# A change to a kernel

A Trainium2 kernel in raw Bass. Each change is traced through the code before it is run; then its result is given, and at the end why.

## The inputs

From the reference program:

~~~python
kernel_name = 'mk_macaron_d4_jaxref_r8_67c879'
~~~

The reference program's inputs, by name, type and shape:

~~~text
L0_attn_x: float32 [4, 512, 128]
L0_attn_Wc_down: float32 [128, 64]
L0_attn_Wq_up: float32 [64, 128]
L0_attn_Wkv_up: float32 [64, 16]
L0_attn_Wc_proj: float32 [128, 128]
L0_ffn_Wg: float32 [128, 8]
L0_ffn_bg: float32 [8]
L0_ffn_We: float32 [8, 128, 128]
L0_ffn_be: float32 [8, 128]
L1_attn_Wq: float32 [128, 128]
L1_attn_bq: float32 [128]
L1_attn_Wk: float32 [128, 128]
L1_attn_bk: float32 [128]
L1_attn_Wv: float32 [128, 128]
L1_attn_bv: float32 [128]
L1_attn_Wo: float32 [128, 128]
L1_attn_bo: float32 [128]
L1_ffn_W_r: float32 [128, 128]
L1_ffn_W_k: float32 [128, 128]
L1_ffn_W_v: float32 [128, 128]
L1_ffn_mu_r: float32 [128]
L1_ffn_mu_k: float32 [128]
L2_attn_Wq: float32 [128, 128]
L2_attn_bq: float32 [128]
L2_attn_Wk: float32 [128, 128]
L2_attn_bk: float32 [128]
L2_attn_Wv: float32 [128, 128]
L2_attn_bv: float32 [128]
L2_attn_Wf: float32 [16, 128]
L2_attn_bf: float32 [16]
L2_attn_Wo: float32 [128, 128]
L2_attn_bo: float32 [128]
L2_ffn_w_gate: int32 [384, 128]
L2_ffn_w_up: int32 [384, 128]
L2_ffn_w_down: int32 [128, 384]
L3_attn_time_decay: float32 [128]
L3_attn_time_first: float32 [128]
L3_attn_time_mix_k: float32 [128]
L3_attn_time_mix_v: float32 [128]
L3_attn_time_mix_r: float32 [128]
L3_attn_Wk: float32 [128, 128]
L3_attn_Wv: float32 [128, 128]
L3_attn_Wr: float32 [128, 128]
L3_attn_Wo: float32 [128, 128]
L3_ffn_Wqkv: float32 [6, 128, 3072]
L3_ffn_q_scale: float32 [6, 64]
L3_ffn_k_scale: float32 [6, 64]
L3_ffn_Wo: float32 [6, 1024, 128]
L3_ffn_ln_g: float32 [6, 128]
L3_ffn_ln_b: float32 [6, 128]
L3_ffn_W1: float32 [6, 128, 682]
L3_ffn_b1: float32 [6, 682]
L3_ffn_W2: float32 [6, 341, 128]
L3_ffn_b2: float32 [6, 128]
~~~

## The kernel

This version passes the check below. Parts that the changes do not touch are left out, as marked.

~~~python
from collections import namedtuple
from contextlib import ExitStack
import concourse.bass as bass
from concourse import mybir
F32 = mybir.dt.float32
BF16 = mybir.dt.bfloat16
I32 = mybir.dt.int32
ALU = mybir.AluOpType
ACT = mybir.ActivationFunctionType
AX = mybir.AxisListType
P = 128
NB, T = 4, 512
TILES = T // P
# ... lines 14 to 18 left out
DEPTH, LHEADS, LD, WIN = 6, 16, 64, 32
PAIRS = LHEADS // 2
INNER = LHEADS * LD
WPT = P // WIN
DI = 341
DIB = [(0, 128), (128, 128), (256, DI - 256)]
# ... lines 25 to 31 stand in the diff
        def sb(name, shape, dt=F32):
            return ctx.enter_context(nc.sbuf_tensor(name, shape, dt))
        psum = ctx.enter_context(nc.psum_tensor("psum", [P, 8 * 512], F32))
        def bank(i):
            return psum[:, i * 512:(i + 1) * 512]
# ... lines 37 to 40 left out
        kept = {n: sb("w_" + n, list(d[n].shape), d[n].dtype) for n in fixed if n not in passing}
# ... lines 42 to 45 left out
        layered = [n for n in d if n.startswith("deep_")]
        deep_kept = [{n: sb(f"{n}_{h}", list(d[n].shape[1:])) for n in layered} for h in range(2)]
        deep_w = [namedtuple("Layer", [n[5:] for n in layered])(*deep_kept[h].values()) for h in range(2)]
        x = sb("x", [P, NB * T])
        z = sb("z", [P, NB * T])
        eps = sb("eps", [P, 1])
        xc = sb("xc", [P, T])
        xc_sq = sb("xc_sq", [P, T])
        std = sb("std", [P, TILES])
        rstd = sb("rstd", [P, TILES])
        xn = sb("xn", [P, 1 + T])
        xn_now, xn_prev = xn[:, 1:1 + T], xn[:, 0:T]
# ... lines 58 to 64 stand in the diff
        gate_w = sb("gate_w", [P, HID])
        up_w = sb("up_w", [P, HID])
        down_w = sb("down_w", [P, HBLK, P])
        arena = sb("arena", [P, ARENA])
        top = [0]
        def new(*shape):
            size = 1
            for s in shape:
                size *= s
            a = arena[:, top[0]:top[0] + size]
            top[0] += size
            assert top[0] <= ARENA, top[0]
            if len(shape) == 2:
                a = a.rearrange("p (a b) -> p a b", b=shape[1])
            elif len(shape) == 3:
                a = a.rearrange("p (a b c) -> p a b c", b=shape[1], c=shape[2])
            return a
        raw = {n: new(*d[n].shape[1:]).bitcast(d[n].dtype) for n in passing}
        def apart(eng):
            eng.sem_inc(g.waits_passed, 1)
        def sems(names):
            names = names.split()
            return namedtuple("Semaphores", names)(*[ctx.enter_context(nc.semaphore(n)) for n in names])
        def link(eng, counter, base):
            n = [0]
            def step(ins):
                n[0] += 1
                ins.then_inc(counter, 1)
                eng.wait_ge(counter, base + n[0])
            return step, n
        g = sems("waits_passed weights_loaded x_loaded pads_zeroed weights_scaled unit_done stored")
# ... lines 96 to 126 stand in the diff
        CM_STEPS = 2
        def chan_pe(pe, u, n, k, b):
            pe.wait_ge(g.unit_done, u)
            ln_pe(pe, n, x[:, unit(b)])
# ... lines 131 to 141 left out
        def chan_dve(dve, u, n, k, b):
            ln_dve(dve, n, x[:, unit(b)], xn_now)
            step, steps = link(dve, cm.cm_step, CM_STEPS * k)
            dve.wait_ge(ln.ln_normed, n + 1)
            step(nc.vector.tensor_tensor(cm_d, xn_now, xn_prev, ALU.subtract))
            for mu, dst in ((w.cm_mu_r, cm_r), (w.cm_mu_k, cm_k)):
                nc.vector.scalar_tensor_tensor(dst, cm_d, mu[:, 0:1], xn_prev, ALU.mult, ALU.add).then_inc(cm.cm_mixed, 1)
# ... lines 149 to 153 left out
            nc.vector.scalar_tensor_tensor(x[:, unit(b)], cm_out, 0.5, x[:, unit(b)], ALU.mult, ALU.add).then_inc(g.unit_done, 1)
            dve.wait_ge(g.unit_done, u + 1)
            assert steps[0] == CM_STEPS
        sw = sems("sw_gate_ready sw_up_ready sw_silu_done sw_gated sw_down_ready")
        top[0] = 0
        sw_silu, sw_h = new(HBLK, T), new(HBLK, T)
        SW_UP = [3, 5, 6]
        def swiglu_pe(pe, u, n, k, b):
            pe.wait_ge(g.unit_done, u)
            ln_pe(pe, n, x[:, unit(b)])
            pe.wait_ge(ln.ln_normed, n + 1)
# ... lines 165 to 176 left out
        def swiglu_dve(dve, u, n, k, b):
# ... lines 178 to 183 left out
            nc.vector.scalar_tensor_tensor(x[:, unit(b)], bank(7), 0.5, x[:, unit(b)], ALU.mult, ALU.add).then_inc(g.unit_done, 1)
            dve.wait_ge(g.unit_done, u + 1)
        mo = sems("moe_logits_ready moe_step moe_shifted moe_exped moe_gates_ready moe_gates_turned moe_gates_kept "
                  "moe_experts_ready moe_weighted moe_summed moe_out_ready")
        top[0] = 0
# ... lines 189 to 193 left out
        MOE_STEPS = 14
# ... lines 195 to 198 left out
        def moe_pe(pe, u, n, k, b):
            pe.wait_ge(g.unit_done, u)
            ln_pe(pe, n, x[:, unit(b)])
            pe.wait_ge(ln.ln_normed, n + 1)
# ... lines 203 to 230 left out
        def moe_act(act, u, n, k, b):
# ... lines 232 to 235 left out
            nc.scalar.activation(gatesT[0:EXPERTS, :], bank(6)[0:EXPERTS, :], ACT.Copy).then_inc(mo.moe_gates_kept, 1)
        def moe_dve(dve, u, n, k, b):
            ln_dve(dve, n, x[:, unit(b)], xn_now)
            step, steps = link(dve, mo.moe_step, MOE_STEPS * k)
# ... lines 240 to 252 left out
            nc.vector.tensor_tensor(lo2, lo, over(m1, G), ALU.subtract).then_inc(mo.moe_shifted, 1)
# ... lines 254 to 260 left out
            nc.vector.tensor_reduce(gsum, ex, AX.X, ALU.add).then_inc(mo2.moe_gsum, 1)
            dve.wait_ge(mo2.moe_gsum, k + 1)
            nc.vector.reciprocal(ginv, gsum).then_inc(mo2.moe_ginv, 1)
# ... lines 264 to 266 left out
            for t in range(TILES):
# ... lines 268 to 274 left out
                nc.vector.tensor_reduce(moe_acc[:, t % 2, :], moe_prod.rearrange("p e o -> p o e"), AX.X,
                                        ALU.add).then_inc(mo.moe_summed, 1)
                dve.wait_ge(mo.moe_summed, TILES * k + t + 1)
            dve.wait_ge(mo.moe_out_ready, TILES * k + TILES)
            nc.vector.scalar_tensor_tensor(x[:, unit(b)], bank(7), 0.5, x[:, unit(b)], ALU.mult, ALU.add).then_inc(g.unit_done, 1)
            dve.wait_ge(g.unit_done, u + 1)
        mo2 = sems("moe_gsum moe_ginv")
        da = sems("da_latent_ready da_latent_kept da_q_ready da_k_ready da_v_ready da_qb_kept da_kb_kept da_rot_ready "
                  "da_roped da_step da_q_kept da_kt_kept da_v_kept da_vm_kept da_scores_ready da_max_kept "
                  "da_max_turned da_max_copied da_st_ready da_probs_ready da_pv_done da_inv_kept da_y_ready da_out_ready")
        top[0] = 0
# ... lines 286 to 293 left out
        def dense_pe(pe, u, n, k, b, causal, other):
            A = TILES * PERQ
            pe.wait_ge(g.unit_done, u)
            ln_pe(pe, n, x[:, unit(b)])
            pe.wait_ge(ln.ln_normed, n + 1)
            if causal:
                nc.tensor.matmul(bank(0)[0:64, :], w.mqa_down[:, :], xn_now, start=True, stop=True).then_inc(da.da_latent_ready, 1)
                pe.wait_ge(da.da_latent_kept, (k - other) + 1)
                src, wq, wk, wv = da_lat[0:64, :], w.mqa_q, w.mqa_k, w.mqa_v
            else:
                src, wq, wk, wv = xn_now, w.ra_wq, w.ra_wk, w.ra_wv
            nc.tensor.matmul(bank(1), wq[:, :], src, start=True, stop=True).then_inc(da.da_q_ready, 1)
            nc.tensor.matmul(bank(2), wk[:, :], src, start=True, stop=True).then_inc(da.da_k_ready, 1)
# ... lines 307 to 367 left out
        def dense_act(act, u, n, k, b, causal, other):
            A = TILES * PERQ
            ln_act(act, n)
            if causal:
                act.wait_ge(da.da_latent_ready, (k - other) + 1)
                nc.scalar.activation(da_lat[0:64, :], bank(0)[0:64, :], ACT.Copy).then_inc(da.da_latent_kept, 1)
                act.wait_ge(da.da_q_ready, k + 1)
                nc.scalar.activation(da_qT, bank(1), ACT.Copy, scale=HD8 ** -0.5).then_inc(da.da_q_kept, 1)
            else:
                act.wait_ge(da.da_q_ready, k + 1)
                nc.scalar.activation(da_qT, bank(1), ACT.Identity, bias=w.ra_bq[:, :]).then_inc(da.da_qb_kept, 1)
                act.wait_ge(da.da_k_ready, k + 1)
                nc.scalar.activation(da_kb, bank(2), ACT.Identity, bias=w.ra_bk[:, :]).then_inc(da.da_kb_kept, 1)
            act.wait_ge(da.da_max_turned, k + 1)
            nc.scalar.activation(da_nm, bank(0), ACT.Copy).then_inc(da.da_max_copied, 1)
# ... lines 383 to 389 left out
        def dense_dve(dve, u, n, k, b, causal, other):
# ... lines 391 to 399 left out
            else:
# ... lines 401 to 403 left out
                nc.vector.tensor_tensor(da_V, bank(3).rearrange("p (t c) -> p t c", c=P),
                                        under(w.ra_bv[:, :], [P, TILES, P]), ALU.add).then_inc(da.da_v_kept, 1)
                for m, (kept, src, dst) in enumerate(((da.da_qb_kept, da_qT, da_qT), (da.da_kb_kept, da_kb, da_kT))):
                    dve.wait_ge(kept, kk + 1)
                    nc.vector.tensor_tensor(da_t1, src, cos, ALU.mult).then_inc(da.da_step, 1)
# ... lines 409 to 411 left out
                    if m == 0:
                        nc.vector.tensor_tensor(da_t1, da_t1, da_t2, ALU.add).then_inc(da.da_roped, 1)
                        dve.wait_ge(da.da_roped, 2 * kk + 1)
                        nc.vector.tensor_scalar(dst, da_t1, HD8 ** -0.5, None, ALU.mult).then_inc(da.da_q_kept, 1)
                        dve.wait_ge(da.da_q_kept, k + 1)
                    else:
                        nc.vector.tensor_tensor(dst, da_t1, da_t2, ALU.add).then_inc(da.da_roped, 1)
# ... lines 419 to 434 left out
            nc.vector.reciprocal(da_inv, bank(7)).then_inc(da.da_inv_kept, 1)
# ... lines 436 to 442 left out
            last.then_inc(g.unit_done, 1)
            dve.wait_ge(g.unit_done, u + 1)
        fo = sems("fo_proj_ready fo_kept fo_floor fo_exped fo_ready fo_step fo_prod fo_sum_ready fo_y_ready fo_out_ready")
        top[0] = 0
# ... lines 447 to 455 left out
        def forget_in_pe(pe, u, n, k, b):
            pe.wait_ge(g.unit_done, u)
            ln_pe(pe, n, x[:, unit(b)])
            pe.wait_ge(ln.ln_normed, n + 1)
            for i, wt in enumerate((w.fo_wq, w.fo_wk, w.fo_wv, w.fo_wf)):
                nc.tensor.matmul(bank(i), wt[:, :], xn_now, start=True, stop=True).then_inc(fo.fo_proj_ready, 1)
        def forget_in_act(act, u, n, k, b):
            ln_act(act, n)
            for i, bias in enumerate((w.fo_bq, w.fo_bk)):
                act.wait_ge(fo.fo_proj_ready, 4 * k + i + 1)
                nc.scalar.activation(fo_b[:, i, :], bank(i), ACT.Identity, bias=bias[:, :]).then_inc(fo.fo_kept, 1)
            act.wait_ge(fo.fo_proj_ready, 4 * k + 3)
            nc.scalar.activation(fo_v[:, unit(b)], bank(2), ACT.Identity, bias=w.fo_bv[:, :]).then_inc(fo.fo_ready, 1)
# ... lines 469 to 471 left out
            nc.scalar.activation(fo_f[:, unit(b)], bank(3), ACT.Sigmoid, bias=w.fo_bf[:, :]).then_inc(fo.fo_ready, 1)
        def forget_in_dve(dve, u, n, k, b):
# ... lines 474 to 477 left out
            for i in range(2):
                nc.vector.scalar_tensor_tensor(fo_phi[i][:, unit(b)], fo_b[:, i, :], 0.0, fo_e[:, i, :], ALU.max,
                                               ALU.add).then_inc(fo2.fo_phi_ready, 1)
            dve.wait_ge(fo2.fo_phi_ready, 2 * k + 2)
            dve.wait_ge(fo.fo_ready, 2 * k + 2)
            nc.vector.tensor_copy(fo_w[:, 0:1], fo_f[:, 0:1]).then_inc(g.unit_done, 1)
            dve.wait_ge(g.unit_done, u + 1)
        fo2 = sems("fo_phi_ready")
# ... lines 486 to 494 left out
        fo2b = sems("fo_used")
        def forget_out_dve(dve, u):
            step, steps = link(dve, fo.fo_step, 0)
            def at(a, s):
                return a[:, s * T:(s + 1) * T]
            for i, (s, r) in enumerate(FO_PAIRS):
# ... lines 501 to 506 left out
                else:
# ... lines 508 to 515 left out
                    step(nc.vector.tensor_tensor(fo_num, fo_num, fo_t, ALU.add))
                if r == 0:
                    step(nc.vector.tensor_scalar(fo_den, fo_den, 1e-6, None, ALU.add))
                    step(nc.vector.reciprocal(fo_t, fo_den))
                    nc.vector.tensor_tensor(fo_y, fo_num, fo_t, ALU.mult).then_inc(fo.fo_y_ready, 1)
                    dve.wait_ge(fo.fo_out_ready, s + 1)
                    nc.vector.scalar_tensor_tensor(at(x, s), bank(2), w.fo_bo[:, 0:1], at(x, s), ALU.add,
                                                   ALU.add).then_inc(g.unit_done, 1)
                    dve.wait_ge(g.unit_done, u + s + 1)
        tm = sems("tm_step tm_mixed tm_k_ready tm_v_ready tm_r_ready tm_ek_kept tm_sr_kept tm_scanned tm_y_ready tm_out_ready")
# ... lines 526 to 532 stand in the diff
            for i, (wt, ready) in enumerate(((w.tm_wk, tm.tm_k_ready), (w.tm_wv, tm.tm_v_ready), (w.tm_wr, tm.tm_r_ready))):
                pe.wait_ge(tm.tm_mixed, 3 * k + i + 1)
                nc.tensor.matmul(bank(i), wt[:, :], tm_in[:, i, :], start=True, stop=True).then_inc(ready, 1)
            pe.wait_ge(tm.tm_y_ready, k + 1)
            nc.tensor.matmul(bank(3), w.tm_wo[:, :], tm_y, start=True, stop=True).then_inc(tm.tm_out_ready, 1)
        def time_act(act, u, n, k, b):
            ln_act(act, n)
# ... lines 540 to 543 left out
        def time_dve(dve, u, n, k, b):
            ln_dve(dve, n, x[:, unit(b)], xn_now)
            step, steps = link(dve, tm.tm_step, TM_STEPS * k)
            dve.wait_ge(ln.ln_normed, n + 1)
            step(nc.vector.tensor_tensor(tm_d, xn_now, xn_prev, ALU.subtract))
            for i, mu in enumerate((w.tm_mk, w.tm_mv, w.tm_mr)):
                nc.vector.scalar_tensor_tensor(tm_in[:, i, :], tm_d, mu[:, 0:1], xn_prev, ALU.mult, ALU.add).then_inc(tm.tm_mixed, 1)
# ... lines 551 to 556 stand in the diff
            dve.wait_ge(tm.tm_scanned, 2 * k + 2)
            nc.vector.scalar_tensor_tensor(tm_num, tm_ekv, eu[:, 0:1], state[:, 0, 0:T], ALU.mult, ALU.add).then_inc(tm2.tm_num_ready, 1)
            step(nc.vector.scalar_tensor_tensor(tm_den, tm_ek, eu[:, 0:1], state[:, 1, 0:T], ALU.mult, ALU.add))
            step(nc.vector.reciprocal(tm_inv, tm_den))
            dve.wait_ge(tm2.tm_num_ready, k + 1)
            step(nc.vector.tensor_tensor(tm_num, tm_num, tm_inv, ALU.mult))
            dve.wait_ge(tm.tm_sr_kept, k + 1)
            nc.vector.tensor_tensor(tm_y, tm_num, tm_sr, ALU.mult).then_inc(tm.tm_y_ready, 1)
            dve.wait_ge(tm.tm_out_ready, k + 1)
            step(nc.vector.tensor_copy(tm_d, bank(3)))
            nc.vector.tensor_tensor(x[:, unit(b)], tm_d, x[:, unit(b)], ALU.add).then_inc(g.unit_done, 1)
# ... lines 568 to 574 stand in the diff
                  "deep_attn_added deep_affine deep_ln_ready deep_gate_ready deep_a_ready deep_gelu_done deep_hidden_ready "
                  "deep_ffn_ready")
# ... lines 577 to 585 stand in the diff
        roped = new(2 * LHEADS, LD)
        turned = new(2 * LHEADS, LD)
        phase_end = top[0]
        top[0] = phase_start
        probs = new(PAIRS, 2, 2 * WIN)
        probsT = new(2, T)
        oT = new(PAIRS, T)
# ... lines 593 to 610 stand in the diff
                        pe.wait_ge(de.deep_rope_parts, 4 * (TILES * k + t))
                    for c in range(4):
                        last = nc.tensor.matmul(bank(c), xs[:, WIN + t * P:WIN + (t + 1) * P], wqkv[:, c * 512:(c + 1) * 512],
                                                start=True, stop=True)
                    last.then_inc(de.deep_qk_ready, 1)
# ... lines 616 to 639 stand in the diff
                if t < TILES:
                    if t >= 2:
                        pe.wait_ge(de.deep_masked, 2 * (TILES * k + t - 1))
                    apart(pe)
                    for pair in range(PAIRS):
                        for j in range(WPT):
                            for r in range(2):
                                r64, wi = slice(64 * r, 64 * r + 64), WPT * t + j
                                last = nc.tensor.matmul(bank(2 * (t % 2) + r)[32 * j:32 * j + 32, pair * 64:pair * 64 + 64],
# ... lines 649 to 654 stand in the diff
                    for half in range(2):
                        if m >= 1:
                            pe.wait_ge(de.deep_probs_kept, 2 * (TILES * k + m - 1) + half + 1)
# ... lines 658 to 661 left out
                    for half in range(2):
# ... lines 663 to 665 left out
                        apart(pe)
                        for c in range(4):
                            pair = 4 * half + c
                            for j in range(WPT):
                                for r in range(2):
                                    r64 = slice(64 * r, 64 * r + 64)
                                    col = c * P + j * WIN
                                    last = nc.tensor.matmul(bank(6 + half)[r64, col:col + WIN],
                                                            V[r64, WPT * m + j, pair * 64:pair * 64 + 64],
                                                            probsT[r64, half, col:col + WIN], start=True, stop=True)
# ... lines 676 to 697 stand in the diff
                    if t >= 1:
                        act.wait_ge(de2.deep_sq_summed, TILES * k + t)
                    for s in range(2):
# ... lines 701 to 721 stand in the diff
                for half in range(2):
                    act.wait_ge(de.deep_probs_turned, 2 * (TILES * k + t) + half + 1)
                    if t >= 1:
                        act.wait_ge(de.deep_pv_done, 2 * (TILES * k + t - 1) + half + 1)
                    nc.scalar.activation(probsT[:, half, :], bank(4 + half), ACT.Copy).then_inc(de.deep_probs_kept, 1)
                for half in range(2):
# ... lines 728 to 748 stand in the diff
            dve.wait_ge(de.deep_tabs_ready, k + 1)
            qk = psum[:, 0:2048].rearrange("p (s h d) -> p s h d", s=2, d=LD)
            for t in range(TILES):
                i = TILES * k + t
                dve.wait_ge(de.deep_qk_squared, 2 * i + 2)
                nc.vector.tensor_reduce(h_sum, qk_sq, AX.X, ALU.add).then_inc(de2.deep_sq_summed, 1)
# ... lines 755 to 758 left out
                for s in range(2):
                    hs = slice(LHEADS * s, LHEADS * (s + 1))
                    shape = [P, LHEADS, LD]
                    nc.vector.tensor_tensor(roped[:, hs, :], qk[:, s], under(tabs[:, 2 * s, t, :], shape),
                                            ALU.mult).then_inc(de.deep_rope_parts, 1)
                    swapped = qk[:, s].rearrange("p h (a e) -> p h a e", a=2)[:, :, ::-1, :]
                    sin = tabs[:, 2 * s + 1, t, :].rearrange("p (o a e) -> p o a e", o=1, a=2).broadcast_to([P, LHEADS, 2, LD // 2])
                    nc.vector.tensor_tensor(turned[:, hs, :].rearrange("p h (a e) -> p h a e", a=2), swapped, sin,
                                            ALU.mult).then_inc(de.deep_rope_parts, 1)
# ... lines 768 to 777 stand in the diff
                i = TILES * k + t
                mask = w.win_mask[:, 1 if t else 0, :]
                dve.wait_ge(de.deep_scores_ready, i + 1)
                if t >= 1:
                    dve.wait_ge(de.deep_probs_turned, 2 * i)
                for r in range(2):
                    nc.vector.tensor_tensor(probs[:, :, r, :], bank(2 * (t % 2) + r).rearrange("p (a c) -> p a c", c=64),
                                            under(mask, [P, PAIRS, 2 * WIN]), ALU.add).then_inc(de.deep_masked, 1)
# ... lines 786 to 788 left out
                nc.vector.tensor_tensor(flat, flat, over(row_max, R), ALU.subtract).then_inc(de.deep_less_max, 1)
                dve.wait_ge(de.deep_exped, i + 1)
                nc.vector.tensor_reduce(row_sum, flat, AX.X, ALU.add).then_inc(de.deep_row_sum, 1)
                dve.wait_ge(de.deep_row_sum, i + 1)
# ... lines 793 to 814 stand in the diff
            plan.append((kind, units, norms, seen.get(same, 0), seen.get(same, 0) - seen.get("only " + kind, 0)))
            if kind == "deep":
                units, norms, many = units + NB + DEPTH * NB + 1, norms + NB + DEPTH * NB, DEPTH * NB
            elif kind == "forget":
                units, norms, many = units + 2 * NB, norms + NB, NB
            else:
                units, norms, many = units + NB, norms + NB, NB
            seen[same] = seen.get(same, 0) + many
            seen["only " + kind] = seen.get("only " + kind, 0) + many
        last_unit = units
        n_fixed = len(fixed)
        block = ctx.enter_context(nc.Block())
# ... lines 827 to 838 stand in the diff
                sp.dma_start(x[:, b * T:(b + 1) * T], d["x"][:, b * T:(b + 1) * T]).then_inc(g.x_loaded, 16)
            for name in fixed:
                dst = raw[name] if name in raw else kept[name]
                sp.dma_start(dst[tuple(slice(None) for _ in dst.shape)], d[name]).then_inc(g.weights_loaded, 16)
            calls = 0
            for kind, u, n, k, other in plan:
                if kind != "deep":
                    continue
                with sp.Fori(0, DEPTH // 2) as i:
                    for h in range(2):
                        free = u + NB + i * (2 * NB) + (h - 1) * NB
                        sp.wait_ge(g.unit_done, free)
                        for name in layered:
                            dst = deep_kept[h][name]
                            src = d[name][bass.ds(i * 2 + h, 1)]
                            if len(src.shape) == 3:
                                src = src.rearrange("l p a -> p (l a)")
                            else:
                                src = src.rearrange("l p a b -> p (l a) b")
                            sp.dma_start(dst[tuple(slice(None) for _ in dst.shape)], src).then_inc(deep_loaded[h], 16)
                calls += 1
# ... lines 860 to 877 stand in the diff
            eng.wait_ge(g.pads_zeroed, PADS)
        @block.tensor
        def _(pe):
            ready(pe)
            pe.wait_ge(g.weights_scaled, 5)
            call = 0
            for kind, u, n, k, other in plan:
                if kind == "moe":
                    per_unit(pe, moe_pe, u, n, k)
                elif kind == "chan":
                    per_unit(pe, chan_pe, u, n, k)
                elif kind == "swiglu":
                    per_unit(pe, swiglu_pe, u, n, k)
                elif kind in ("mqa", "rope"):
                    per_unit(pe, dense_pe, u, n, k, kind == "mqa", other)
                elif kind == "time":
                    per_unit(pe, time_pe, u, n, k)
                elif kind == "forget":
                    per_unit(pe, forget_in_pe, u, n, k)
                    forget_out_pe(pe, u + NB)
                elif kind == "deep":
# ... lines 899 to 908 stand in the diff
            ready(act)
            nc.scalar.activation(eu[:, :], w.tm_first[:, :], ACT.Exp).then_inc(tm3.tm_const, 1)
            nc.scalar.activation(ew[:, :], w.tm_decay[:, :], ACT.Exp).then_inc(tm3.tm_const, 1)
            act.wait_ge(tm3.tm_const, 2)
            nc.scalar.activation(ew[:, :], ew[:, :], ACT.Exp, scale=-1.0).then_inc(tm3.tm_const, 1)
            call = 0
            for kind, u, n, k, other in plan:
                if kind == "moe":
                    per_unit(act, moe_act, u, n, k)
                elif kind == "chan":
                    per_unit(act, chan_act, u, n, k)
                elif kind == "swiglu":
                    per_unit(act, swiglu_act, u, n, k)
                elif kind in ("mqa", "rope"):
                    per_unit(act, dense_act, u, n, k, kind == "mqa", other)
                elif kind == "time":
                    per_unit(act, time_act, u, n, k)
                elif kind == "forget":
                    per_unit(act, forget_in_act, u, n, k)
# ... lines 928 to 937 stand in the diff
            ready(dve)
            for src, dst in ((raw["sw_gate"], gate_w), (raw["sw_up"], up_w), (raw["sw_down"], down_w)):
                whole = tuple(slice(None) for _ in dst.shape)
                done = g.unit_done if dst is down_w else g.weights_scaled
                nc.vector.tensor_scalar(dst[whole], src[whole], 1.0 / 127.0, None, ALU.mult).then_inc(done, 1)
# ... lines 943 to 945 left out
            dve.wait_ge(tm3.tm_const, 3)
            call = 0
            for kind, u, n, k, other in plan:
# ... lines 949 to 954 left out
                elif kind in ("mqa", "rope"):
                    per_unit(dve, dense_dve, u, n, k, kind == "mqa", other)
                elif kind == "time":
                    per_unit(dve, time_dve, u, n, k)
                elif kind == "forget":
                    per_unit(dve, forget_in_dve, u, n, k)
                    forget_out_dve(dve, u + NB)
                elif kind == "deep":
                    with dve.Fori(0, NB) as b:
# ... lines 964 to 973 stand in the diff
def constants(np):
    f = np.float32
    p = np.arange(P)
    c = {"ident": np.eye(P, dtype=f), "avg": np.full((P, P), 1.0 / P, f)}
# ... lines 978 to 1009 left out
def laid_out(np, v):
# ... lines 1011 to 1043 left out
    w2 = np.zeros((DEPTH, 3 * P, P), v["L3_ffn_W2"].dtype)
# ... lines 1045 to 1070 left out
~~~

## The check

Each version is built for the chip and then run in the instruction-level simulator with its race detector on. The run must end, and the outputs must be finite and agree with the reference within bounds. A version can fail by a data race, a semaphore race, a deadlock, NaN or inf, wrong values, a read of memory that it has not written, or a refusal by the build. The simulator fills memory that was never written with NaN and refuses most reads of bytes that still belong to an earlier tile.

## Change 1, to the kernel above

~~~diff
--- before.py
+++ after.py
@@ -25,7 +25,7 @@
 LN_EPS = 1e-5
 NORM_FLOOR = 1e-24
 FAR = 1e30
-ARENA = 20000
+ARENA = 21200
 SUBLAYERS = ["moe", "mqa", "moe", "chan", "rope", "chan", "swiglu", "forget", "swiglu", "deep", "time", "deep"]
 def program(nc, d, out, sublayers):
     with ExitStack() as ctx:
@@ -58,7 +58,6 @@
         xs = sb("xs", [P, WIN + T])
         xs_now = xs[:, WIN:WIN + T]
         mx = sb("mx", [P, TILES, P])
-        state = sb("state", [P, 2, 1 + T])
         deep_kT = sb("deep_kT", [P, PAIRS, WIN + T])
         ew = sb("ew", [P, 1])
         eu = sb("eu", [P, 1])
@@ -96,31 +95,47 @@
         ln = sems("ln_mean_ready ln_centred ln_squared ln_var_ready ln_std_ready ln_rstd_ready ln_rstd_spread ln_normed")
         def unit(b):
             return bass.ds(b * T, T)
-        def ln_pe(pe, n, src):
-            nc.tensor.matmul(bank(4), w.avg[:, :], src, start=True, stop=True).then_inc(ln.ln_mean_ready, 1)
+        def ln_pe_mean(pe, n, src, a):
+            nc.tensor.matmul(bank(a), w.avg[:, :], src, start=True, stop=True).then_inc(ln.ln_mean_ready, 1)
+        def ln_pe_var(pe, n, v):
             pe.wait_ge(ln.ln_squared, n + 1)
             for t in range(TILES):
-                last = nc.tensor.matmul(bank(5)[:, t:t + 1], xc_sq[:, t * P:(t + 1) * P], w.avg[:, 0:1],
+                last = nc.tensor.matmul(bank(v)[:, t:t + 1], xc_sq[:, t * P:(t + 1) * P], w.avg[:, 0:1],
                                         start=True, stop=True)
             last.then_inc(ln.ln_var_ready, 1)
+        def ln_pe_spread(pe, n, a):
             pe.wait_ge(ln.ln_rstd_ready, n + 1)
             for t in range(TILES):
-                last = nc.tensor.matmul(bank(4)[:, t * P:(t + 1) * P], rstd[:, t:t + 1].broadcast_to([P, P]),
+                last = nc.tensor.matmul(bank(a)[:, t * P:(t + 1) * P], rstd[:, t:t + 1].broadcast_to([P, P]),
                                         w.ident[:, :], start=True, stop=True)
             last.then_inc(ln.ln_rstd_spread, 1)
-        def ln_act(act, n):
+        def ln_pe(pe, n, src):
+            ln_pe_mean(pe, n, src, 4)
+            ln_pe_var(pe, n, 5)
+            ln_pe_spread(pe, n, 4)
+        def ln_act_square(act, n):
             act.wait_ge(ln.ln_centred, n + 1)
             nc.scalar.activation(xc_sq[:, :], xc[:, :], ACT.Square).then_inc(ln.ln_squared, 1)
+        def ln_act_std(act, n, v):
             act.wait_ge(ln.ln_var_ready, n + 1)
-            nc.scalar.activation(std[:, :], bank(5)[:, 0:TILES], ACT.Sqrt, bias=eps[:, :]).then_inc(ln.ln_std_ready, 1)
-        def ln_dve(dve, n, src, dst):
+            nc.scalar.activation(std[:, :], bank(v)[:, 0:TILES], ACT.Sqrt, bias=eps[:, :]).then_inc(ln.ln_std_ready, 1)
+        def ln_act(act, n):
+            ln_act_square(act, n)
+            ln_act_std(act, n, 5)
+        def ln_dve_centre(dve, n, src, a):
             dve.wait_ge(ln.ln_mean_ready, n + 1)
-            nc.vector.tensor_tensor(xc[:, :], src, bank(4), ALU.subtract).then_inc(ln.ln_centred, 1)
+            nc.vector.tensor_tensor(xc[:, :], src, bank(a), ALU.subtract).then_inc(ln.ln_centred, 1)
+        def ln_dve_rstd(dve, n):
             dve.wait_ge(ln.ln_std_ready, n + 1)
             nc.vector.reciprocal(rstd[:, :], std[:, :]).then_inc(ln.ln_rstd_ready, 1)
+        def ln_dve_scale(dve, n, dst, a):
             dve.wait_ge(ln.ln_rstd_spread, n + 1)
             dve.wait_ge(ln.ln_centred, n + 1)
-            nc.vector.tensor_tensor(dst, xc[:, :], bank(4), ALU.mult).then_inc(ln.ln_normed, 1)
+            nc.vector.tensor_tensor(dst, xc[:, :], bank(a), ALU.mult).then_inc(ln.ln_normed, 1)
+        def ln_dve(dve, n, src, dst):
+            ln_dve_centre(dve, n, src, 4)
+            ln_dve_rstd(dve, n)
+            ln_dve_scale(dve, n, dst, 4)
         cm = sems("cm_step cm_mixed cm_r_ready cm_k_ready cm_r_done cm_relu_done cm_squared cm_v_ready")
         top[0] = 0
         cm_d, cm_r, cm_k, cm_gate, cm_relu, cm_sq, cm_out = (new(T) for _ in range(7))
@@ -526,7 +541,8 @@
         top[0] = 0
         tm_d, tm_in, tm_ek, tm_ekv, tm_sr = new(T), new(3, T), new(T), new(T), new(T)
         tm_num, tm_den, tm_inv, tm_y = new(T), new(T), new(T), new(T)
-        TM_STEPS = 6
+        state = new(2, 1 + T)
+        TM_STEPS = 7
         def time_pe(pe, u, n, k, b):
             pe.wait_ge(g.unit_done, u)
             ln_pe(pe, n, x[:, unit(b)])
@@ -551,6 +567,7 @@
             dve.wait_ge(tm.tm_ek_kept, k + 1)
             dve.wait_ge(tm.tm_v_ready, k + 1)
             step(nc.vector.tensor_tensor(tm_ekv, bank(1), tm_ek, ALU.mult))
+            step(nc.vector.memset(state[:, :, 0:1], 0.0))
             for i, src in enumerate((tm_ekv, tm_ek)):
                 nc.vector.tensor_tensor_scan(state[:, i, 1:1 + T], ew[:, 0:1].broadcast_to([P, T]), src, 0.0, ALU.mult,
                                              ALU.add).then_inc(tm.tm_scanned, 1)
@@ -568,7 +585,7 @@
             dve.wait_ge(g.unit_done, u + 1)
             assert steps[0] == TM_STEPS
         tm2 = sems("tm_num_ready")
-        de = sems("deep_loaded_even deep_loaded_odd deep_tabs_ready deep_shifted deep_qk_ready deep_qk_squared deep_rope_parts deep_step "
+        de = sems("deep_loaded_even deep_loaded_odd deep_tabs_ready deep_shifted deep_ffn_shifted deep_qk_ready deep_qk_squared deep_rope_parts deep_recip "
                   "deep_std_ready deep_summed deep_roped deep_turned deep_turn_kept deep_v_ready deep_v_kept "
                   "deep_scores_ready deep_masked deep_max deep_less_max deep_exped deep_row_sum deep_row_inv "
                   "deep_probs_ready deep_probs_turned deep_probs_kept deep_pv_done deep_o_kept deep_attn_ready "
@@ -577,9 +594,7 @@
         deep_loaded = (de.deep_loaded_even, de.deep_loaded_odd)
         top[0] = 0
         tabs = new(4, TILES, LD)
-        qT_start = top[0]
         qT = new(PAIRS, T)
-        V_start = top[0]
         V = new(T // WIN, T)
         phase_start = top[0]
         qk_sq = new(2 * LHEADS, LD)
@@ -593,18 +608,97 @@
         top[0] = max(top[0], phase_end)
         h_sum, h_clamped, h_std, h_inv = (new(2 * LHEADS) for _ in range(4))
         row_max, row_sum, row_inv = (new(LHEADS) for _ in range(3))
-        attention_end = top[0]
-        top[0] = qT_start
-        dn = new(T)
-        gelu, hidden = new(3, T), new(3, T)
-        assert top[0] <= V_start
-        top[0] = attention_end
+        hidden = new(3, T)
+        xf = xn[:, 0:T]
+        dn = xc[:, :]
+        gelu = xc_sq[:, :]
         H2 = [P, 2 * LHEADS, LD]
-        def deep_pe(pe, u, n, k, b, h):
+        def deep_ffn_pe(pe, piece, f):
+            if f is None:
+                return
+            u, n, k, b, h = f
+            W = deep_w[h]
+            if piece == "mean":
+                pe.wait_ge(de.deep_ffn_shifted, 2 * k + 2)
+                ln_pe_mean(pe, n, xf, 6)
+            elif piece == "var":
+                ln_pe_var(pe, n, 7)
+            elif piece == "spread":
+                ln_pe_spread(pe, n, 6)
+            elif piece == "down":
+                pe.wait_ge(de.deep_gelu_done, 3 * k + 3)
+                for j, (c0, m) in enumerate(DIB):
+                    pe.wait_ge(de.deep_hidden_ready, 3 * k + j + 1)
+                    last = nc.tensor.matmul(bank(6), W.w2[0:m, j, :], hidden[0:m, j, :], start=(j == 0), stop=(j == 2))
+                last.then_inc(de.deep_ffn_ready, 1)
+            else:
+                j = piece
+                c0, m = DIB[j]
+                if j == 0:
+                    pe.wait_ge(de.deep_ln_ready, k + 1)
+                else:
+                    pe.wait_ge(de.deep_gelu_done, 3 * k + j)
+                nc.tensor.matmul(bank(6)[0:m, :], W.w1[:, DI + c0:DI + c0 + m], dn, start=True, stop=True).then_inc(de.deep_gate_ready, 1)
+                if j > 0:
+                    pe.wait_ge(de.deep_hidden_ready, 3 * k + j)
+                nc.tensor.matmul(bank(7)[0:m, :], W.w1[:, c0:c0 + m], dn, start=True, stop=True).then_inc(de.deep_a_ready, 1)
+        def deep_ffn_act(act, piece, f):
+            if f is None:
+                return
+            u, n, k, b, h = f
+            W = deep_w[h]
+            if piece == "square":
+                ln_act_square(act, n)
+            elif piece == "std":
+                ln_act_std(act, n, 7)
+            elif piece == "affine":
+                act.wait_ge(ln.ln_normed, n + 1)
+                nc.scalar.activation(dn, dn, ACT.Identity, bias=W.vec[:, 1:2], scale=W.vec[:, 0:1]).then_inc(de.deep_ln_ready, 1)
+            else:
+                j = piece
+                c0, m = DIB[j]
+                act.wait_ge(de.deep_gate_ready, 3 * k + j + 1)
+                if j > 0:
+                    act.wait_ge(de.deep_hidden_ready, 3 * k + j)
+                nc.scalar.activation(gelu[0:m, :], bank(6)[0:m, :], ACT.Gelu, bias=W.vec[0:m, 6 + j:7 + j]).then_inc(de.deep_gelu_done, 1)
+        def deep_ffn_dve(dve, piece, f):
+            if f is None:
+                return
+            u, n, k, b, h = f
+            W = deep_w[h]
+            zu = z[:, bass.ds(b * T, T)]
+            if piece == "start":
+                dve.wait_ge(de.deep_attn_ready, k + 1)
+                nc.vector.tensor_tensor(zu, bank(6), zu, ALU.add).then_inc(de.deep_attn_added, 1)
+                dve.wait_ge(de.deep_attn_added, k + 1)
+                apart(dve)
+                nc.vector.tensor_copy(xf[0:64, :], z[0:64, bass.ds(b * T, T)]).then_inc(de.deep_ffn_shifted, 1)
+                nc.vector.tensor_copy(xf[64:P, 1:T], z[64:P, bass.ds(b * T, T - 1)]).then_inc(de.deep_ffn_shifted, 1)
+                dve.wait_ge(de.deep_ffn_shifted, 2 * k + 2)
+            elif piece == "centre":
+                ln_dve_centre(dve, n, xf, 6)
+            elif piece == "rstd":
+                ln_dve_rstd(dve, n)
+            elif piece == "scale":
+                ln_dve_scale(dve, n, dn, 6)
+            elif piece == "end":
+                dve.wait_ge(de.deep_ffn_ready, k + 1)
+                nc.vector.scalar_tensor_tensor(zu, bank(6), W.vec[:, 2:3], zu, ALU.add, ALU.add).then_inc(g.unit_done, 1)
+            else:
+                j = piece
+                c0, m = DIB[j]
+                dve.wait_ge(de.deep_gelu_done, 3 * k + j + 1)
+                dve.wait_ge(de.deep_a_ready, 3 * k + j + 1)
+                nc.vector.scalar_tensor_tensor(hidden[0:m, j, :], bank(7)[0:m, :], W.vec[0:m, 3 + j:4 + j], gelu[0:m, :],
+                                               ALU.add, ALU.mult).then_inc(de.deep_hidden_ready, 1)
+        FFN_PE = ["mean", "var", "spread", 0, 1, 2, "down"]
+        FFN_ACT = ["square", "std", "affine", 0, 1, 2]
+        FFN_DVE = ["start", "centre", "rstd", "scale", 0, 1, 2, "end"]
+        def deep_pe(pe, u, n, k, b, h, f):
             W = deep_w[h]
             wqkv = W.wqkv
-            pe.wait_ge(g.unit_done, u)
-            pe.wait_ge(de.deep_shifted, 2 * (2 * k) + 2)
+            vw = wqkv[:, 2 * INNER:3 * INNER].rearrange("c (p r d) -> c r p d", r=2, d=LD)
+            pe.wait_ge(de.deep_shifted, 2 * k + 2)
             for t in range(TILES + 1):
                 if t < TILES:
                     if t >= 1:
@@ -616,24 +710,27 @@
                 for m in range(4):
                     if t < TILES:
                         wi = WPT * t + m
-                        if wi >= 2:
-                            pe.wait_ge(de.deep_v_kept, T // WIN * k + wi - 1)
-                        vw = wqkv[:, 2 * INNER:3 * INNER].rearrange("c (p r d) -> c r p d", r=2, d=LD)
+                        if wi >= 1:
+                            pe.wait_ge(de.deep_v_kept, T // WIN * k + wi)
                         for r in range(2):
-                            last = nc.tensor.matmul(bank(4 + wi % 2)[64 * r:64 * r + 64, :], xs[:, WIN * wi:WIN * wi + 2 * WIN],
+                            last = nc.tensor.matmul(bank(4)[64 * r:64 * r + 64, :], xs[:, WIN * wi:WIN * wi + 2 * WIN],
                                                     vw[:, r, :, :], start=True, stop=True)
                         last.then_inc(de.deep_v_ready, 1)
                     if t >= 1:
                         i = 4 * (t - 1) + m
                         if m == 0:
                             pe.wait_ge(de.deep_roped, TILES * k + t)
-                        if i >= 2:
-                            pe.wait_ge(de.deep_turn_kept, 4 * TILES * k + i - 1)
+                        if i >= 1:
+                            pe.wait_ge(de.deep_turn_kept, 4 * TILES * k + i)
                         for c in range(4):
                             pair = 4 * m + c
-                            last = nc.tensor.matmul(bank(6 + i % 2)[:, c * P:(c + 1) * P],
+                            last = nc.tensor.matmul(bank(5)[:, c * P:(c + 1) * P],
                                                     roped[:, 2 * pair:2 * pair + 2, :], w.ident[:, :], start=True, stop=True)
                         last.then_inc(de.deep_turned, 1)
+                    if t == TILES and m >= 1:
+                        deep_ffn_pe(pe, m - 1, f)
+                if t in (0, 2, 3):
+                    deep_ffn_pe(pe, {0: "mean", 2: "var", 3: "spread"}[t], f)
             pe.wait_ge(de.deep_turn_kept, 4 * TILES * (k + 1))
             pe.wait_ge(de.deep_v_kept, T // WIN * (k + 1))
             for t in range(TILES + 1):
@@ -649,6 +746,8 @@
                                                         qT[r64, pair, wi * WIN:(wi + 1) * WIN],
                                                         deep_kT[r64, pair, wi * WIN:(wi + 2) * WIN], start=True, stop=True)
                     last.then_inc(de.deep_scores_ready, 1)
+                    if t == 0:
+                        deep_ffn_pe(pe, "down", f)
                 if t >= 1:
                     m = t - 1
                     pe.wait_ge(de.deep_probs_ready, TILES * k + m + 1)
@@ -676,22 +775,10 @@
                         last.then_inc(de.deep_pv_done, 1)
             pe.wait_ge(de.deep_o_kept, 2 * TILES * (k + 1))
             for pair in range(PAIRS):
-                last = nc.tensor.matmul(bank(0), W.wo[:, pair, :], oT[:, pair, :], start=(pair == 0), stop=(pair == PAIRS - 1))
+                last = nc.tensor.matmul(bank(6), W.wo[:, pair, :], oT[:, pair, :], start=(pair == 0), stop=(pair == PAIRS - 1))
             last.then_inc(de.deep_attn_ready, 1)
-            pe.wait_ge(de.deep_shifted, 2 * (2 * k + 1) + 2)
-            ln_pe(pe, n, xs_now)
-            pe.wait_ge(de.deep_ln_ready, k + 1)
-            for j, (c0, m) in enumerate(DIB):
-                nc.tensor.matmul(bank(j)[0:m, :], W.w1[:, DI + c0:DI + c0 + m], dn, start=True, stop=True).then_inc(de.deep_gate_ready, 1)
-            for j, (c0, m) in enumerate(DIB):
-                nc.tensor.matmul(bank(5 + j)[0:m, :], W.w1[:, c0:c0 + m], dn, start=True, stop=True).then_inc(de.deep_a_ready, 1)
-            for j, (c0, m) in enumerate(DIB):
-                pe.wait_ge(de.deep_hidden_ready, 3 * k + j + 1)
-                last = nc.tensor.matmul(bank(3), W.w2[0:m, j, :], hidden[0:m, j, :], start=(j == 0), stop=(j == 2))
-            last.then_inc(de.deep_ffn_ready, 1)
-        def deep_act(act, u, n, k, b, h):
+        def deep_act(act, u, n, k, b, h, f):
             W = deep_w[h]
-            act.wait_ge(g.unit_done, u)
             for t in range(TILES + 1):
                 if t < TILES:
                     act.wait_ge(de.deep_qk_ready, TILES * k + t + 1)
@@ -701,21 +788,27 @@
                         nc.scalar.activation(qk_sq[:, LHEADS * s:LHEADS * (s + 1), :],
                                              psum[:, 1024 * s:1024 * (s + 1)].rearrange("p (h d) -> p h d", d=LD),
                                              ACT.Square).then_inc(de.deep_qk_squared, 1)
+                else:
+                    deep_ffn_act(act, "affine", f)
                 for m in range(4):
                     if t < TILES:
                         wi = WPT * t + m
                         act.wait_ge(de.deep_v_ready, T // WIN * k + wi + 1)
-                        nc.scalar.activation(V[:, wi, :], bank(4 + wi % 2), ACT.Copy).then_inc(de.deep_v_kept, 1)
+                        nc.scalar.activation(V[:, wi, :], bank(4), ACT.Copy).then_inc(de.deep_v_kept, 1)
                     if m == 1 and t < TILES:
                         act.wait_ge(de2.deep_clamped, TILES * k + t + 1)
                         nc.scalar.activation(h_std, h_clamped, ACT.Sqrt).then_inc(de.deep_std_ready, 1)
                     if t >= 1:
                         i = 4 * (t - 1) + m
                         act.wait_ge(de.deep_turned, 4 * TILES * k + i + 1)
-                        src = bank(6 + i % 2).rearrange("p (c t) -> p c t", t=P)
+                        src = bank(5).rearrange("p (c t) -> p c t", t=P)
                         c0, tok = 4 * (m % 2), (t - 1) * P
                         dst = qT[:, c0:c0 + 4, tok:tok + P] if m < 2 else deep_kT[:, c0:c0 + 4, WIN + tok:WIN + tok + P]
                         nc.scalar.activation(dst, src, ACT.Copy).then_inc(de.deep_turn_kept, 1)
+                    if t == TILES and m >= 1:
+                        deep_ffn_act(act, m - 1, f)
+                if t in (1, 2):
+                    deep_ffn_act(act, {1: "square", 2: "std"}[t], f)
             for t in range(TILES):
                 act.wait_ge(de.deep_less_max, TILES * k + t + 1)
                 nc.scalar.activation(probs, probs, ACT.Exp).then_inc(de.deep_exped, 1)
@@ -728,21 +821,13 @@
                     act.wait_ge(de.deep_pv_done, 2 * (TILES * k + t) + half + 1)
                     nc.scalar.activation(oT[:, 4 * half:4 * half + 4, t * P:(t + 1) * P],
                                          bank(6 + half).rearrange("p (c t) -> p c t", t=P), ACT.Copy).then_inc(de.deep_o_kept, 1)
-            ln_act(act, n)
-            act.wait_ge(ln.ln_normed, n + 1)
-            nc.scalar.activation(dn, dn, ACT.Identity, bias=W.vec[:, 1:2], scale=W.vec[:, 0:1]).then_inc(de.deep_ln_ready, 1)
-            for j, (c0, m) in enumerate(DIB):
-                act.wait_ge(de.deep_gate_ready, 3 * k + j + 1)
-                nc.scalar.activation(gelu[0:m, j, :], bank(j)[0:m, :], ACT.Gelu, bias=W.vec[0:m, 6 + j:7 + j]).then_inc(de.deep_gelu_done, 1)
-        def deep_dve(dve, u, n, k, b, h):
+        def deep_dve(dve, u, n, k, b, h, f):
             W = deep_w[h]
-            zb = b * T
-            def shift(i):
-                apart(dve)
-                nc.vector.tensor_copy(xs[0:64, WIN:WIN + T], z[0:64, bass.ds(zb, T)]).then_inc(de.deep_shifted, 1)
-                nc.vector.tensor_copy(xs[64:P, WIN + 1:WIN + T], z[64:P, bass.ds(zb, T - 1)]).then_inc(de.deep_shifted, 1)
-                dve.wait_ge(de.deep_shifted, 2 * (2 * k + i) + 2)
-            shift(0)
+            dve.wait_ge(g.unit_done, u - 3)
+            apart(dve)
+            nc.vector.tensor_copy(xs[0:64, WIN:WIN + T], z[0:64, bass.ds(b * T, T)]).then_inc(de.deep_shifted, 1)
+            nc.vector.tensor_copy(xs[64:P, WIN + 1:WIN + T], z[64:P, bass.ds(b * T, T - 1)]).then_inc(de.deep_shifted, 1)
+            deep_ffn_dve(dve, "start", f)
             nc.vector.tensor_tensor(tabs, w.rope64[:, :, :, :],
                                     W.scales.rearrange("p (a o) d -> p a o d", o=1).broadcast_to([P, 4, TILES, LD]),
                                     ALU.mult).then_inc(de.deep_tabs_ready, 1)
@@ -768,10 +853,14 @@
                 dve.wait_ge(de.deep_rope_parts, 4 * (i + 1))
                 nc.vector.tensor_tensor(roped, roped, turned, ALU.add).then_inc(de.deep_summed, 1)
                 dve.wait_ge(de.deep_std_ready, i + 1)
-                nc.vector.reciprocal(h_inv, h_std).then_inc(de.deep_step, 1)
-                dve.wait_ge(de.deep_step, i + 1)
+                nc.vector.reciprocal(h_inv, h_std).then_inc(de.deep_recip, 1)
+                dve.wait_ge(de.deep_recip, i + 1)
                 dve.wait_ge(de.deep_summed, i + 1)
                 nc.vector.tensor_tensor(roped, roped, over(h_inv, H2), ALU.mult).then_inc(de.deep_roped, 1)
+                if t in (0, 2, 3):
+                    deep_ffn_dve(dve, {0: "centre", 2: "rstd", 3: "scale"}[t], f)
+            for piece in (0, 1, 2, "end"):
+                deep_ffn_dve(dve, piece, f)
             R = [P, LHEADS, 2 * WIN]
             flat = probs.rearrange("p a r c -> p (a r) c")
             for t in range(TILES):
@@ -793,22 +882,8 @@
                 nc.vector.reciprocal(row_inv, row_sum).then_inc(de.deep_row_inv, 1)
                 dve.wait_ge(de.deep_row_inv, i + 1)
                 nc.vector.tensor_tensor(flat, flat, over(row_inv, R), ALU.mult).then_inc(de.deep_probs_ready, 1)
-            zu = z[:, bass.ds(zb, T)]
-            dve.wait_ge(de.deep_attn_ready, k + 1)
-            nc.vector.tensor_tensor(zu, bank(0), zu, ALU.add).then_inc(de.deep_attn_added, 1)
-            dve.wait_ge(de.deep_attn_added, k + 1)
-            shift(1)
-            ln_dve(dve, n, xs_now, dn)
-            for j, (c0, m) in enumerate(DIB):
-                dve.wait_ge(de.deep_gelu_done, 3 * k + j + 1)
-                dve.wait_ge(de.deep_a_ready, 3 * k + j + 1)
-                nc.vector.scalar_tensor_tensor(hidden[0:m, j, :], bank(5 + j)[0:m, :], W.vec[0:m, 3 + j:4 + j], gelu[0:m, j, :],
-                                               ALU.add, ALU.mult).then_inc(de.deep_hidden_ready, 1)
-            dve.wait_ge(de.deep_ffn_ready, k + 1)
-            nc.vector.scalar_tensor_tensor(zu, bank(3), W.vec[:, 2:3], zu, ALU.add, ALU.add).then_inc(g.unit_done, 1)
-            dve.wait_ge(g.unit_done, u + 1)
         de2 = sems("deep_sq_summed deep_clamped")
-        tm3 = sems("tm_const")
+        tm3 = sems("tm_const xn_zeroed")
         plan, units, norms, seen = [], 1, 0, {}
         for kind in sublayers:
             same = "dense" if kind in ("mqa", "rope") else kind
@@ -827,12 +902,20 @@
         def per_unit(eng, body, u, n, k, *more):
             with eng.Fori(0, NB) as b:
                 body(eng, b + u, b + n, b + k, b, *more)
-        def deep_pairs(eng, body, u, n, k):
+        def deep_pairs(eng, body, ffn, pieces, u, n, k, call):
             with eng.Fori(0, DEPTH // 2) as i:
+                def count(h, b):
+                    m = i * (2 * NB) + b + h * NB
+                    return m + u, m + n, m + k, b, h
                 for h in range(2):
-                    with eng.Fori(0, NB) as b:
-                        m = i * (2 * NB) + b + h * NB
-                        body(eng, m + u, m + n, m + k, b, h, i)
+                    eng.wait_ge(deep_loaded[h], i * N_DEEP + (call * DEPTH // 2 + 1) * N_DEEP)
+                    body(eng, *count(h, 0), count(0, NB - 1) if h else None)
+                    with eng.Fori(1, NB) as b:
+                        body(eng, *count(h, b), count(h, b - 1))
+                last = count(1, NB - 1)
+                for piece in pieces:
+                    ffn(eng, piece, last)
+        N_DEEP = 16 * len(layered)
         @block.sync
         def _(sp):
             for b in range(NB):
@@ -860,18 +943,14 @@
             sp.wait_ge(g.unit_done, last_unit)
             sp.dma_start(out, x[:, :]).then_inc(g.stored, 16)
             sp.wait_ge(g.stored, 16)
-        N_DEEP = 16 * len(layered)
-        def deep_waits(eng, call, i, h):
-            eng.wait_ge(deep_loaded[h], i * N_DEEP + (call * DEPTH // 2 + 1) * N_DEEP)
         @block.gpsimd
         def _(pool):
             nc.gpsimd.memset(xn[:, 0:1], 0.0).then_inc(g.pads_zeroed, 1)
             nc.gpsimd.memset(xs[:, 0:WIN + 1], 0.0).then_inc(g.pads_zeroed, 1)
             nc.gpsimd.memset(mx[:, :, :], 0.0).then_inc(g.pads_zeroed, 1)
-            nc.gpsimd.memset(state[:, :, 0:1], 0.0).then_inc(g.pads_zeroed, 1)
             nc.gpsimd.memset(deep_kT[:, :, 0:WIN], 0.0).then_inc(g.pads_zeroed, 1)
             nc.gpsimd.memset(eps[:, :], LN_EPS).then_inc(g.pads_zeroed, 1)
-        PADS = 6
+        PADS = 5
         def ready(eng):
             eng.wait_ge(g.x_loaded, 16 * NB)
             eng.wait_ge(g.weights_loaded, 16 * n_fixed)
@@ -899,10 +978,7 @@
                     with pe.Fori(0, NB) as b:
                         pe.wait_ge(g.unit_done, b + u)
                         ln_pe(pe, b + n, x[:, unit(b)])
-                    def body(eng, u_, n_, k_, b, h, i):
-                        deep_waits(eng, call, i, h)
-                        deep_pe(eng, u_, n_, k_, b, h)
-                    deep_pairs(pe, body, u + NB, n + NB, k)
+                    deep_pairs(pe, deep_pe, deep_ffn_pe, FFN_PE, u + NB, n + NB, k, call)
                     call += 1
         @block.scalar
         def _(act):
@@ -928,10 +1004,7 @@
                 elif kind == "deep":
                     with act.Fori(0, NB) as b:
                         ln_act(act, b + n)
-                    def body(eng, u_, n_, k_, b, h, i):
-                        deep_waits(eng, call, i, h)
-                        deep_act(eng, u_, n_, k_, b, h)
-                    deep_pairs(act, body, u + NB, n + NB, k)
+                    deep_pairs(act, deep_act, deep_ffn_act, FFN_ACT, u + NB, n + NB, k, call)
                     call += 1
         @block.vector
         def _(dve):
@@ -964,10 +1037,10 @@
                         ln_dve(dve, b + n, x[:, unit(b)], z[:, unit(b)])
                         dve.wait_ge(ln.ln_normed, b + (n + 1))
                         nc.vector.tensor_copy(h_sum[:, 0:1], rstd[:, 0:1]).then_inc(g.unit_done, 1)
-                    def body(eng, u_, n_, k_, b, h, i):
-                        deep_waits(eng, call, i, h)
-                        deep_dve(eng, u_, n_, k_, b, h)
-                    deep_pairs(dve, body, u + NB, n + NB, k)
+                    deep_pairs(dve, deep_dve, deep_ffn_dve, FFN_DVE, u + NB, n + NB, k, call)
+                    dve.wait_ge(g.unit_done, u + NB + DEPTH * NB)
+                    nc.vector.memset(xn[:, 0:1], 0.0).then_inc(tm3.xn_zeroed, 1)
+                    dve.wait_ge(tm3.xn_zeroed, call + 1)
                     nc.vector.scalar_tensor_tensor(x[:, :], z[:, :], 0.5, x[:, :], ALU.mult, ALU.add).then_inc(g.unit_done, 1)
                     dve.wait_ge(g.unit_done, u + NB + DEPTH * NB + 1)
                     call += 1
~~~

### Trace

1. Hunks in order.
- `ARENA` goes from 20000 to 21200. The standalone `state` tile is removed.
- `ln_*` is split into pieces with bank parameters. The whole-norm callers keep banks 4 and 5.
- `time`: `state = new(2, 1 + T)`, a new DVE memset, and `TM_STEPS` 7.
- `de` gains `deep_ffn_shifted`, and `deep_step` becomes `deep_recip`. `hidden` gets its own arena space. `xf` is on `xn`, `dn` on `xc`, and `gelu` on `xc_sq`.
- New `deep_ffn_pe/act/dve` pieces run for unit `f`, the previous unit, on banks 6 and 7.
- `deep_pe/act/dve`: V uses only bank 4, the turns use only bank 5, and the attention output goes to bank 6. The `unit_done` waits go, and DVE waits `u - 3`.
- `deep_pairs` pipelines. `PADS` becomes 5. `xn[:, 0:1]` is zeroed again after each deep call.

2. Arena, in floats. `tabs` 1024, `qT` 4096 and `V` 8192 give `phase_start` 13312. Phase one adds 3 × 2048 and reaches 19456. Phase two adds 1024 + 1024 + 4096 and also reaches 19456. The seven small tiles add 176, for 19632, and `hidden` adds 1536, for 21168. That is below 21200. Per partition the arena grows by 4800 bytes and `state` returns 4104, so the net growth is 696 bytes.

3. `time`. The steps are `tm_d`, `tm_ekv`, memset, `tm_den`, `tm_inv`, the product and the copy: seven, matching `TM_STEPS = 7`. Column 0 of `state` is written on DVE through `step`, which waits, before `state[:, 0, 0:T]` is read. `state` occupies 5632 to 6658, over `V` of a deep call, but that call's closing `unit_done` wait precedes it. The remaining pool memsets are xn, xs, mx, deep_kT and eps: five.

4. Is `dve.wait_ge(g.unit_done, u - 3)` enough for the shift? Let the deep units start at U. Unit U+m reads z[b], last written by the "end" of unit U+m-4, whose increment makes the counter U+m-3. At m = 0 the writer is the first pre-loop norm, which brings the counter to U-3. At m = 4 (h=1, b=0), it waits U+1, the end of unit U, which ran in body m = 1. At m = 5, f is m = 4, so z[0] is being changed while z[1] is read. The counter suffices, and only DVE increments it in these loops.

5. Does overwriting `xs` meet a late PE read? PE waits `deep_v_kept, T // WIN * (k + 1)` before any scores, and DVE has waited those `deep_scores_ready`. Q, K and V reads are therefore over.

6. Does the pipeline deadlock? Body with f:
- DVE: shift, then "start", which waits `deep_attn_ready` from the preceding PE body. PE t=0 issues QK and four V groups, then "mean" after `deep_ffn_shifted`. DVE t=0 ends with "centre".
- ACT "square" ends its t=1. PE "var" ends t=2, ACT "std" ends its t=2, and DVE "rstd" ends its t=2. PE t=2 needs only rope parts and `deep_roped` from DVE t=1, already issued.
- PE "spread" ends t=3. It needs ACT's t=3 copies, which need `deep_clamped` from DVE t=3, before "scale". ACT "affine" opens t=4.
- At t=4, m=1, PE sends turn 13, then gate 0 and a 0. ACT copies turn 13, then Gelu 0. DVE does hidden 0. At m=2, gate 1 waits gelu 1 and a 1 waits hidden 1, and neither waits on m=2. m=3 repeats this.
- "down" follows scores t=0, which need nothing from this DVE "end". DVE then takes "end" and the masks.
No cycle appears. The tail list, with no body, keeps the same order.

7. Single-buffered banks. V wi ≥ 1 waits `T // WIN * k + wi`, exactly the copies of 0..wi-1. Turn i ≥ 1 waits `4 * TILES * k + i`, likewise. For wi = 0 and i = 0, banks 4 and 5 last held transposed probabilities. ACT copied those before the `deep_o_kept` that PE awaited. Lines 663-665 are left out, but the ACT order and that wait cover it. On first entry, DVE's `ln_normed` waits precede the shift that PE awaits.

8. Bank 6 in turn:
- PV is read by ACT, and `deep_o_kept` releases it.
- The attention output is read by "start", and `deep_ffn_shifted` then releases "mean".
- The mean is read by "centre". "spread" waits on `ln_rstd_ready`, which comes later on DVE.
- The spread is read by "scale", and gate 0 waits `deep_ln_ready`. Gates 1 and 2 and "down" wait the Gelus.
- "end" reads it, and the next PV waits `deep_probs_ready`, produced later on DVE. The Trainium skill's PSUM page states that the VectorE queue is strict FIFO, and its VectorE page that the next op starts after the pipe empties. So the read is finished by then.
Bank 7: var is read by "std" before a 0. a 1 and a 2 wait the hidden of the one before, and PV comes after the last.

9. Aliases. `xf[64:P, 1:T]` leaves column 0 of the upper half zero from the pad, since `xn_now` never writes it. Column 0 of the lower half is overwritten, and `memset(xn[:, 0:1], 0.0)` with its `xn_zeroed` wait repairs it before time reads `xn_prev`. `dn` overwrites `xc` in place on the same addresses. The next "centre" follows hidden 2, which waited a 2. `gelu` starts after "std", so PE has read `xc_sq`. Gelu j waits hidden j. The next "square" waits `ln_centred`, later on DVE than every `gelu` read.

10. Arena across bodies. `oT` covers `roped` and `turned`. "start" waits `deep_attn_ready`, which means `oT` was read, before the new rope writes. With `f` None after a pair, the tail's "start" already waited. ACT's `qk_sq` over `probs` and `probsT` waits `deep_qk_ready`, after all earlier PV. `hidden` overlaps nothing in deep, and DVE "end" waits `deep_ffn_ready` before the next unit rewrites it.

11. Weights. The reload of h=0 at i waits U + 8i - 4, reached by the "end" of (i-1, h=0, b=3) inside the next h=1 body. The reload of h=1 waits U + 8i, reached by the tail. Both follow the FFN's last use through `deep_w[h]` of `f`. Neither wait depends on a body that needs the reload itself. The expression `call * DEPTH // 2` gives 0 and then 3.

12. Norm indices: f's `n` runs in unit order, one FFN norm per unit, so the `ln` counts remain consecutive. `deep_shifted` now rises by 2 per unit, matching `2 * k + 2`.

13. Weighing: no fault found. The riskiest access is PV into bank 6 after the delayed "end". It is closed by PE's wait on `deep_probs_ready`, a DVE product later than "end". Remaining doubt lies in the left-out lines and in how strictly the detector treats order on one engine. The forecast is a pass.

Verdict before the run: it passes the check (chance of passing: 82 in 100).

### Result

The version passed the check.

## Why change 1 passed

A near version failed with a data race:

~~~text
PsumBankConflict: PSUM bank conflict (core 0): PE WRITE(psum) and the earlier Activation READ(psum) both use PSUM bank 6, partitions 0-31, and nothing orders them: the earlier instruction is Activation instruction #809 and engine PE is only synchronized with Activation instructions through #808.
Prior Instruction I-10567 : ACT Activation wait:S[deep_hidden_ready]>=R[Activation_tmp_10556] out=[dt.float32@xc_sq_set:[[512, 85], [1, 512]]] in=[dt.float32@psum_set+3072:[[4096, 85], [1, 512]], dt.float32@deep_vec_0_set+8:[[9, 85], [1, 1]], 1, 0] func=ActivationFunctionType.Gelu  update:S[deep_gelu_done]++1
[cut]
~~~

From that version to this one:

~~~diff
--- before.py
+++ after.py
@@ -627,4 +627,5 @@
                 ln_pe_spread(pe, n, 6)
             elif piece == "down":
+                pe.wait_ge(de.deep_gelu_done, 3 * k + 3)
                 for j, (c0, m) in enumerate(DIB):
                     pe.wait_ge(de.deep_hidden_ready, 3 * k + j + 1)
~~~

It holds because "down" begins with `pe.wait_ge(de.deep_gelu_done, 3 * k + 3)`. Its first matmul overwrites `bank(6)`, which holds gate 2 until the third Gelu has read it.

The per-piece wait does not cover that. At j = 0 it asks only for `deep_hidden_ready` 3k+1, which implies Gelu 0. The earlier a 2 matmul waits for 3k+2, which implies Gelu 1. Nothing else makes PE wait for Gelu 2 before that write; the wait for hidden 2 comes only at j = 2.

The near version lacks just this wait. Its message names the ACT read as a Gelu on 85 partitions, which matches `(256, DI - 256)`. The bias is at `deep_vec` offset 8, which is column 6 + 2, and the input is at psum 3072 = 6 × 512, bank 6. The PE write is not printed; it is likely the j = 0 "down" matmul. PE was ordered only through Activation #808, and the read is #809.

The deciding rule, in the message and on the Trainium skill's PSUM page, is that two engines' accesses to one bank and quadrant must be ordered. The page says such a collision raises an error and mostly corrupts reads. The chip was not run.

The trace in hindsight. The forecast was right. Step 8 decided it: it says "down" waits the Gelus. Step 13 instead ranked PV after "end" as riskiest.

Step 6 is false in "PE t=2 needs only rope parts and `deep_roped` from DVE t=1". At m = 2, turn i = 6 waits for turn copy 5, which ACT issues after `deep_clamped` of t=2. DVE issues that before "rstd", so no cycle follows. Its "gate 1 waits gelu 1 and a 1 waits hidden 1" is also off by one in its own numbering: both waits ask for 3k+1, which is Gelu 0 and hidden 0.

Step 9 is false in "Gelu j waits hidden j". The wait is 3k+j, so it covers hidden j-1; Gelu 0 has none.

Step 8 leaves out the VectorE page's qualification that an op not held starts earlier. Step 7 leans partly on left-out lines. The pass settles the doubt about the checker, not the chip.

To carry over. When a pipelined piece reuses a PSUM bank, check that its first write waits for the bank's last reader. A per-piece semaphore may, at the first piece, cover only an earlier reader.
